# Rebalancing the hot-table and gathered-table split, with a smaller gather ring, six-wide transpose groups, two dot-product bank pairs and a reordered step schedule

A Trainium2 kernel in raw Bass, reviewed for correctness before it was run.

## The reference

~~~python
import numpy as np
import jax
import jax.numpy as jnp
def _softmax(x, axis=-1):
    return jax.nn.softmax(x, axis=axis)
def _gelu(x):
    return jax.nn.gelu(x, approximate=True)
def _silu(x):
    return jax.nn.silu(x)
def _sigmoid(x):
    return jax.nn.sigmoid(x)
def _layernorm(x, axis=-1, eps=1e-05):
    m = jnp.mean(x, axis=axis, keepdims=True)
    v = jnp.var(x, axis=axis, keepdims=True)
    return (x - m) / jnp.sqrt(v + eps)
def _scatter_add(tgt, idx, src, axis=0):
    return tgt.at[idx].add(src)
def _segment_sum(src, seg, n):
    return jax.ops.segment_sum(src, seg, n)
kernel_name = 'mk_dlrm_tower_d1_rec_r8_602d09'
def setup_inputs(seed: int=0):
    np.random.seed(seed)
    _w = jnp.asarray
    def _rec_inputs():
        import jax
        import jax.numpy as jnp
        _tk = jax.random.key(seed)
        dense_ctx = jax.random.normal(jax.random.fold_in(_tk, 190), (512, 16), jnp.float32)
        ids = jnp.stack([jax.random.randint(jax.random.fold_in(_tk, 200 + f), (512,), 0, v, jnp.int32) for f, v in enumerate([125000, 1000, 12500, 12500, 1250, 12500, 12500, 12500, 1250, 12500, 12500, 12500, 1000, 1000, 1250, 1000, 12500, 1000, 1250, 1000, 1000, 1000, 1000, 1000, 1000, 1000, 1000])], axis=1)
        tbl_0 = 0.05 * jax.random.normal(jax.random.fold_in(_tk, 500 + 0), (125000, 128), jnp.float32)
        tbl_1 = 0.05 * jax.random.normal(jax.random.fold_in(_tk, 500 + 1), (1000, 128), jnp.float32)
        tbl_2 = 0.05 * jax.random.normal(jax.random.fold_in(_tk, 500 + 2), (12500, 128), jnp.float32)
        tbl_3 = 0.05 * jax.random.normal(jax.random.fold_in(_tk, 500 + 3), (12500, 128), jnp.float32)
        tbl_4 = 0.05 * jax.random.normal(jax.random.fold_in(_tk, 500 + 4), (1250, 128), jnp.float32)
        tbl_5 = 0.05 * jax.random.normal(jax.random.fold_in(_tk, 500 + 5), (12500, 128), jnp.float32)
        tbl_6 = 0.05 * jax.random.normal(jax.random.fold_in(_tk, 500 + 6), (12500, 128), jnp.float32)
        tbl_7 = 0.05 * jax.random.normal(jax.random.fold_in(_tk, 500 + 7), (12500, 128), jnp.float32)
        tbl_8 = 0.05 * jax.random.normal(jax.random.fold_in(_tk, 500 + 8), (1250, 128), jnp.float32)
        tbl_9 = 0.05 * jax.random.normal(jax.random.fold_in(_tk, 500 + 9), (12500, 128), jnp.float32)
        tbl_10 = 0.05 * jax.random.normal(jax.random.fold_in(_tk, 500 + 10), (12500, 128), jnp.float32)
        tbl_11 = 0.05 * jax.random.normal(jax.random.fold_in(_tk, 500 + 11), (12500, 128), jnp.float32)
        tbl_12 = 0.05 * jax.random.normal(jax.random.fold_in(_tk, 500 + 12), (1000, 128), jnp.float32)
        tbl_13 = 0.05 * jax.random.normal(jax.random.fold_in(_tk, 500 + 13), (1000, 128), jnp.float32)
        tbl_14 = 0.05 * jax.random.normal(jax.random.fold_in(_tk, 500 + 14), (1250, 128), jnp.float32)
        tbl_15 = 0.05 * jax.random.normal(jax.random.fold_in(_tk, 500 + 15), (1000, 128), jnp.float32)
        tbl_16 = 0.05 * jax.random.normal(jax.random.fold_in(_tk, 500 + 16), (12500, 128), jnp.float32)
        tbl_17 = 0.05 * jax.random.normal(jax.random.fold_in(_tk, 500 + 17), (1000, 128), jnp.float32)
        tbl_18 = 0.05 * jax.random.normal(jax.random.fold_in(_tk, 500 + 18), (1250, 128), jnp.float32)
        tbl_19 = 0.05 * jax.random.normal(jax.random.fold_in(_tk, 500 + 19), (1000, 128), jnp.float32)
        tbl_20 = 0.05 * jax.random.normal(jax.random.fold_in(_tk, 500 + 20), (1000, 128), jnp.float32)
        tbl_21 = 0.05 * jax.random.normal(jax.random.fold_in(_tk, 500 + 21), (1000, 128), jnp.float32)
        tbl_22 = 0.05 * jax.random.normal(jax.random.fold_in(_tk, 500 + 22), (1000, 128), jnp.float32)
        tbl_23 = 0.05 * jax.random.normal(jax.random.fold_in(_tk, 500 + 23), (1000, 128), jnp.float32)
        tbl_24 = 0.05 * jax.random.normal(jax.random.fold_in(_tk, 500 + 24), (1000, 128), jnp.float32)
        tbl_25 = 0.05 * jax.random.normal(jax.random.fold_in(_tk, 500 + 25), (1000, 128), jnp.float32)
        tbl_26 = 0.05 * jax.random.normal(jax.random.fold_in(_tk, 500 + 26), (1000, 128), jnp.float32)
        _rk = jax.random.fold_in(_tk, 7)
        W_top1 = 0.0521996 * jax.random.normal(jax.random.fold_in(_tk, 801), (367, 512), jnp.float32)
        W_top2 = 0.0441942 * jax.random.normal(jax.random.fold_in(_tk, 802), (512, 256), jnp.float32)
        W_top3 = 0.0625 * jax.random.normal(jax.random.fold_in(_tk, 803), (256, 1), jnp.float32)
        b_top1 = jnp.zeros((512,), jnp.float32)
        b_top2 = jnp.zeros((256,), jnp.float32)
        return (dense_ctx, ids, tbl_0, tbl_1, tbl_2, tbl_3, tbl_4, tbl_5, tbl_6, tbl_7, tbl_8, tbl_9, tbl_10, tbl_11, tbl_12, tbl_13, tbl_14, tbl_15, tbl_16, tbl_17, tbl_18, tbl_19, tbl_20, tbl_21, tbl_22, tbl_23, tbl_24, tbl_25, tbl_26, W_top1, b_top1, W_top2, b_top2, W_top3)
    dense_ctx, ids, tbl_0, tbl_1, tbl_2, tbl_3, tbl_4, tbl_5, tbl_6, tbl_7, tbl_8, tbl_9, tbl_10, tbl_11, tbl_12, tbl_13, tbl_14, tbl_15, tbl_16, tbl_17, tbl_18, tbl_19, tbl_20, tbl_21, tbl_22, tbl_23, tbl_24, tbl_25, tbl_26, W_top1, b_top1, W_top2, b_top2, W_top3 = _rec_inputs()
    def _L0_rec_setup():
        import jax, jax.numpy as jnp
        import numpy as np
        def _tri_indices(num_feas):
            return np.array([i * num_feas + j for j in range(1, num_feas) for i in range(j)], dtype=np.int32)
        key = jax.random.key(seed)
        batch, num_feas, embed_dim = (2048, 27, 128)
        inputs = jax.random.normal(key, (batch, num_feas, embed_dim), dtype=jnp.float32)
        return {'inputs': inputs, 'num_feas': num_feas}
    _L0_rec_all = _L0_rec_setup()
    _L0_rec_in = {k: v for k, v in _L0_rec_all.items() if k in ()}
    del _L0_rec_all
    return {'dense_ctx': dense_ctx, 'ids': ids, 'tbl_0': tbl_0, 'tbl_1': tbl_1, 'tbl_2': tbl_2, 'tbl_3': tbl_3, 'tbl_4': tbl_4, 'tbl_5': tbl_5, 'tbl_6': tbl_6, 'tbl_7': tbl_7, 'tbl_8': tbl_8, 'tbl_9': tbl_9, 'tbl_10': tbl_10, 'tbl_11': tbl_11, 'tbl_12': tbl_12, 'tbl_13': tbl_13, 'tbl_14': tbl_14, 'tbl_15': tbl_15, 'tbl_16': tbl_16, 'tbl_17': tbl_17, 'tbl_18': tbl_18, 'tbl_19': tbl_19, 'tbl_20': tbl_20, 'tbl_21': tbl_21, 'tbl_22': tbl_22, 'tbl_23': tbl_23, 'tbl_24': tbl_24, 'tbl_25': tbl_25, 'tbl_26': tbl_26, 'W_top1': W_top1, 'b_top1': b_top1, 'W_top2': W_top2, 'b_top2': b_top2, 'W_top3': W_top3}
def reference(dense_ctx, ids, tbl_0, tbl_1, tbl_2, tbl_3, tbl_4, tbl_5, tbl_6, tbl_7, tbl_8, tbl_9, tbl_10, tbl_11, tbl_12, tbl_13, tbl_14, tbl_15, tbl_16, tbl_17, tbl_18, tbl_19, tbl_20, tbl_21, tbl_22, tbl_23, tbl_24, tbl_25, tbl_26, W_top1, b_top1, W_top2, b_top2, W_top3):
    import jax
    import jax.numpy as jnp
    def _L0_rec_ref(inputs, num_feas):
        import jax, jax.numpy as jnp
        import numpy as np
        def _tri_indices(num_feas):
            return np.array([i * num_feas + j for j in range(1, num_feas) for i in range(j)], dtype=np.int32)
        dot = jnp.einsum('bnd,bmd->bnm', inputs, inputs)
        idx = jnp.asarray(_tri_indices(num_feas))
        flat = dot.reshape(inputs.shape[0], num_feas * num_feas)
        return flat[:, idx]
    e = jnp.stack([tbl_0[ids[:, 0]], tbl_1[ids[:, 1]], tbl_2[ids[:, 2]], tbl_3[ids[:, 3]], tbl_4[ids[:, 4]], tbl_5[ids[:, 5]], tbl_6[ids[:, 6]], tbl_7[ids[:, 7]], tbl_8[ids[:, 8]], tbl_9[ids[:, 9]], tbl_10[ids[:, 10]], tbl_11[ids[:, 11]], tbl_12[ids[:, 12]], tbl_13[ids[:, 13]], tbl_14[ids[:, 14]], tbl_15[ids[:, 15]], tbl_16[ids[:, 16]], tbl_17[ids[:, 17]], tbl_18[ids[:, 18]], tbl_19[ids[:, 19]], tbl_20[ids[:, 20]], tbl_21[ids[:, 21]], tbl_22[ids[:, 22]], tbl_23[ids[:, 23]], tbl_24[ids[:, 24]], tbl_25[ids[:, 25]], tbl_26[ids[:, 26]]], axis=1)
    z = _L0_rec_ref(e, 27)
    z = z.reshape(z.shape[0], -1)
    h = jnp.concatenate([z, dense_ctx], axis=1)
    h = jnp.maximum(h @ W_top1 + b_top1, 0.0)
    h = jnp.maximum(h @ W_top2 + b_top2, 0.0)
    y = h @ W_top3
    return y
_drawn_inputs = setup_inputs
def setup_inputs(seed=0):
    import zlib
    import numpy as np
    out = dict(_drawn_inputs(seed))
    spreads = {'b_top1': (0.0, 0.1), 'b_top2': (0.0, 0.1)}
    factors = {}
    for name, (base, spread) in spreads.items():
        noise = np.random.default_rng([zlib.crc32(name.encode()), seed]).standard_normal(out[name].shape)
        drawn = base * np.exp(spread * noise) if base else spread * noise
        out[name] = jnp.asarray(drawn.astype(out[name].dtype))
    for name, factor in factors.items():
        out[name] = (out[name] * factor).astype(out[name].dtype)
    return out
~~~

## The kernel before

This version passed the check below.

~~~python
from contextlib import ExitStack
import numpy as np
import concourse.bass as bass
from concourse import mybir
P = 128
T = 4
B = T * P
F = 27
RING = F - 1
HALF = RING // 2
COLS = HALF + 1
DENSE = 16
H1, H2 = 512, 256
N1, N2 = H1 // P, H2 // P
KT = 4
LAST_K = 96
HOT = 13
CH = 8
PAIR = 2
ONEHOTS = 6
RAWS = 3
SPLITS = 4
PER = 4
GB = 8
SLOTS = 32
WARM = 4
V = [125000, 1000, 12500, 12500, 1250, 12500, 12500, 12500, 1250, 12500, 12500, 12500, 1000,
     1000, 1250, 1000, 12500, 1000, 1250, 1000, 1000, 1000, 1000, 1000, 1000, 1000, 1000]
ROWS = 1000
HOT_F = [f for f in range(F) if V[f] == ROWS][:HOT]
GAT_F = [f for f in range(F) if f not in HOT_F]
ORDER = GAT_F + HOT_F
NG = len(GAT_F)
GG = [list(range(a, min(a + PER, NG))) for a in range(0, NG, PER)]
PAIRS = [list(range(a, min(a + PAIR, HOT))) for a in range(0, HOT, PAIR)]
IDS = 3
BY_ACT = [2 if b == len(PAIRS) - 1 else 1 for b in range(len(PAIRS))]
BY_DVE = [CH - n for n in BY_ACT]
FIRST = [sum(BY_DVE[:b]) for b in range(len(PAIRS) + 1)]
GIVES = [[1, 3, n - 1] for n in BY_DVE]
def gives_until(u):
    b = max(x for x in range(len(PAIRS)) if FIRST[x] <= u)
    return sum(map(len, GIVES[:b])) + sum(c < u - FIRST[b] for c in GIVES[b]) + 1
F32 = mybir.dt.float32
F32R = mybir.dt.float32r
I32 = mybir.dt.int32
I16 = mybir.dt.int16
U32 = mybir.dt.uint32
ALU = mybir.AluOpType
ACT = mybir.ActivationFunctionType
STEPS = """
    hot 0 0, turn 0 0, hot 0 1, turn 0 1, hot 1 0, turn 0 2, turn 0 3, hot 1 1, turn 1 0, hot 2 0, turn 1 1,
    hot 2 1, turn 1 2, turn 1 3, hot 3 0, turn 2 0, hot 3 1, turn 2 1, hot 4 0, turn 2 2, turn 2 3, hot 4 1,
    hot 5 0, turn 3 0, turn 3 1, hot 5 1, hot 6 0, turn 3 2, hot 6 1, turn 3 3,
    dots 0 0, dots 0 1, dots 1 0, dots 1 1, l1 0, dots 2 0, dots 2 1, l2 0, l1 1, dots 3 0, dots 3 1,
    l3 0, l2 1, l1 2, l3 1, l2 2, l3 2, l1 3, l2 3, l3 3"""
STEPS = [(x.split()[0], *map(int, x.split()[1:])) for x in STEPS.split(",")]
TURNS = [x[1:] for x in STEPS if x[0] == "turn"]
def build(nc, ids, ids_hot, hot_rows, tables, dense, w1, w2, wb, consts, take_c, out):
    with ExitStack() as ctx:
        def sb(name, shape, dt=F32):
            return ctx.enter_context(nc.sbuf_tensor(name, shape, dt))
        def sem(name):
            return ctx.enter_context(nc.semaphore(name))
        ids_sb = sb("ids_sb", [P, T * F], I32)
        csb = sb("csb", [P, P + 2 * CH])
        mask = sb("mask", [P, HALF], I32)
        idsb = sb("idsb", [P, IDS, PAIR, B], I16)
        raw = sb("raw", [P, RAWS, CH * P])
        hi = sb("hi", [P, SPLITS, CH * P], F32R)
        lo = sb("lo", [P, SPLITS, CH * P], F32R)
        onehot = sb("onehot", [P, ONEHOTS, PAIR * B], F32R)
        away = sb("away", [P, PAIR * B])
        onehot_a = sb("onehot_a", [P, 2, PAIR * B], F32R)
        E = sb("E", [P, T, NG, P])
        eT = sb("eT", [P, B, SLOTS])
        G = sb("G", [P, KT, B])
        w1_sb = sb("w1_sb", [P, KT, H1])
        w2_sb = sb("w2_sb", [P, N1, H2])
        wb_sb = sb("wb_sb", [P, 2 * N2])
        h1 = raw[:, 0, :].rearrange("p (t n) -> p t n", t=2)
        h2 = raw[:, 1, 0:2 * H2].rearrange("p (t n) -> p t n", t=2)
        y = sb("y", [P, T])
        ident = csb[:, 0:P]
        ps = ctx.enter_context(nc.psum_tensor("ps", [P, 8, 512], F32))
        TURN, L1, L2, DOTS = 2, 0, 1, (4, 6, 2)
        ids_in, const_in, dense_in, w_in = sem("ids_in"), sem("const_in"), sem("dense_in"), sem("w_in")
        idsb_in = [sem(f"idsb_in{b}") for b in range(len(PAIRS))]
        raw_in = [sem(f"raw_in{k}") for k in range(HOT)]
        gathered = {(t, g): sem(f"gathered{t}_{g}") for t in range(T) for g in range(len(GG))}
        G_zero, pad_set = sem("G_zero"), sem("pad_set")
        hi_done, lo_done, ids_out = sem("hi_done"), sem("lo_done"), sem("ids_out")
        onehot_done, onehot_given = sem("onehot_done"), sem("onehot_given")
        away_done, onehot_a_done = sem("away_done"), sem("onehot_a_done")
        pair_done, hot_out = sem("pair_done"), sem("hot_out")
        turn_done, turn_out = sem("turn_done"), sem("turn_out")
        dots_done, base_out, dots_out = sem("dots_done"), sem("base_out"), sem("dots_out")
        l1_done, l1_out = sem("l1_done"), sem("l1_out")
        l2_done, l2_out = sem("l2_done"), sem("l2_out")
        l3_done, l3_out, stored = sem("l3_done"), sem("l3_out"), sem("stored")
        block = ctx.enter_context(nc.Block())
        def ids_bank(b):
            return 4 + 2 * (b % 2)
        def dots_bank(t, w):
            return DOTS[(2 * t + w) % 3]
        def spread(t, w, s, first, n):
            b0 = dots_bank(t, w)
            src = ps[32 * s:32 * s + F, b0:b0 + 2, 0:GB * 2 * F].rearrange("p b (g r j) -> p r j b g", r=2, j=F)
            return src[:, s % 2, first:first + 4 * (n - 1) + 1:4, :, :]
        def place(t, w, s, m, n):
            c0 = t * P + 32 * s + 2 * GB * w
            return G[32 * m:32 * m + F, 0:n, c0:c0 + 2 * GB].rearrange("p k (b g) -> p k b g", b=2)
        @block.sync
        def _(sp):
            sp.dma_start(ids_sb[:, :], ids).then_inc(ids_in, 16)
            for b in range(len(PAIRS)):
                k0, n = PAIRS[b][0], len(PAIRS[b])
                if b >= IDS:
                    sp.wait_ge(onehot_a_done, b - IDS + 1)
                if b:
                    sp.dma_start(idsb[:, b % IDS, 0:n, :],
                                 ids_hot[:, k0:k0 + n, :].to_broadcast([P, n, B])).then_inc(idsb_in[b], 16)
                for k in PAIRS[b]:
                    if k >= RAWS:
                        sp.wait_ge(lo_done, k - RAWS + 1)
                    sp.dma_start(raw[:, k % RAWS, :], hot_rows[:, k, :]).then_inc(raw_in[k], 16)
                if b == 2:
                    sp.wait_ge(G_zero, 1)
                    sp.dma_start(G[64:64 + DENSE + 1, KT - 1, :], dense).then_inc(dense_in, 16)
                    sp.dma_start(w1_sb[:, :, :], w1).then_inc(w_in, 16)
                    sp.dma_start(w2_sb[:, :, :], w2.rearrange("(k p) n -> p k n", p=P)).then_inc(w_in, 16)
                    sp.dma_start(wb_sb[:, :], wb).then_inc(w_in, 16)
                    sp.dma_start(mask[:, :], take_c).then_inc(w_in, 16)
            sp.wait_ge(l3_out, T)
            sp.dma_start(out.rearrange("(p t) f -> p (t f)", t=T), y[:, :]).then_inc(stored, 16)
            sp.wait_ge(stored, 16)
        @block.gpsimd
        def _(pool):
            pool.wait_ge(ids_in, 16)
            for t in range(T):
                for g, slots in enumerate(GG):
                    for slot in slots:
                        f = ORDER[slot]
                        pool.indirect_dma_start(
                            out=E[:, t, slot, :], out_offset=None, in_=tables[f],
                            in_offset=bass.IndirectOffsetOnAxis(
                                ap=ids_sb[:, t * F + f:t * F + f + 1].bitcast(U32), axis=0),
                        ).then_inc(gathered[t, g], 16)
        @block.tensor
        def _(pe):
            def hot(b, half):
                if half == 0 and b:
                    pe.wait_ge(hot_out, PAIR * b)
                for c in range(half * CH // 2, (half + 1) * CH // 2):
                    u = FIRST[b] + c
                    if c < BY_DVE[b]:
                        pe.wait_ge(onehot_done, u + 1)
                    elif c == BY_DVE[b]:
                        pe.wait_ge(onehot_a_done, b + 1)
                    for j, k in enumerate(PAIRS[b]):
                        if c == 0:
                            pe.wait_ge(lo_done, k + 1)
                        rows = slice(c * P, (c + 1) * P)
                        if c < BY_DVE[b]:
                            cols = onehot[:, u % ONEHOTS, j * B:(j + 1) * B]
                        else:
                            a = (c - BY_DVE[b]) * len(PAIRS[b]) + j
                            cols = onehot_a[:, b % 2, a * B:(a + 1) * B]
                        pe.matmul(ps[:, j, :], hi[:, k % SPLITS, rows], cols, start=(c == 0), stop=False)
                        mm = pe.matmul(ps[:, j, :], lo[:, k % SPLITS, rows], cols, start=False, stop=(c == CH - 1))
                    if c in GIVES[b]:
                        mm.then_inc(onehot_given, 1)
                    elif c == CH - 1:
                        mm.then_inc(pair_done, 1)
            def turn(t, g):
                i = TURNS.index((t, g))
                pe.wait_ge(gathered[t, g], 16 * len(GG[g]))
                if i >= 2:
                    pe.wait_ge(turn_out, i - 1)
                for q, slot in enumerate(GG[g]):
                    mm = pe.transpose(ps[:, TURN + i % 2, q * P:(q + 1) * P], E[:, t, slot, :], ident)
                mm.then_inc(turn_done, 1)
            def dots(t, w):
                if w == 0:
                    pe.wait_ge(turn_out, TURNS.index((t, len(GG) - 1)) + 1)
                    if t == 0:
                        pe.wait_ge(hot_out, HOT)
                        pe.wait_ge(pad_set, 1)
                v = 2 * t + w
                if v == 2:
                    pe.wait_ge(turn_out, len(TURNS))
                if v >= 3:
                    pe.wait_ge(dots_out, 4 * (v - 2))
                for g in range(2 * GB):
                    at = (g % GB) * 2 * F
                    for h in range(2):
                        c = t * P + 64 * h + 2 * (2 * GB * w + g)
                        mm = pe.matmul(ps[64 * h:64 * h + 64, dots_bank(t, w) + g // GB, at:at + 2 * F],
                                       eT[:, c:c + 2, :].rearrange("p s f -> p (s f)"), eT[:, c:c + 2, 0:F], start=True, stop=True)
                mm.then_inc(dots_done, 1)
            def layer1(t):
                if t == 0:
                    pe.wait_ge(w_in, 64)
                    pe.wait_ge(dense_in, 16)
                else:
                    pe.wait_ge(l1_out, t)
                pe.wait_ge(dots_out, 8 * (t + 1))
                for n in range(N1):
                    for k in range(KT):
                        rows = LAST_K if k == KT - 1 else P
                        mm = pe.matmul(ps[:, L1, n * P:(n + 1) * P], w1_sb[0:rows, k, n * P:(n + 1) * P],
                                       G[0:rows, k, t * P:(t + 1) * P], start=(n == 0 and k == 0),
                                       stop=(k == KT - 1), skip_group_check=True)
                mm.then_inc(l1_done, 1)
            def layer2(t):
                if t:
                    pe.wait_ge(l3_out, t)
                pe.wait_ge(l1_out, t + 1)
                for n in range(N2):
                    for k in range(N1):
                        mm = pe.matmul(ps[:, L2, n * P:(n + 1) * P], w2_sb[:, k, n * P:(n + 1) * P],
                                       h1[:, t % 2, k * P:(k + 1) * P], start=(n == 0 and k == 0),
                                       stop=(k == N1 - 1), skip_group_check=True)
                mm.then_inc(l2_done, 1)
            def layer3(t):
                pe.wait_ge(l2_out, t + 1)
                for k in range(N2):
                    mm = pe.matmul(ps[:, L2, H2:H2 + 1], h2[:, t % 2, k * P:(k + 1) * P],
                                   wb_sb[:, N2 + k:N2 + k + 1], start=(k == 0), stop=(k == N2 - 1))
                mm.then_inc(l3_done, 1)
            pe.wait_ge(G_zero, 1)
            for _ in range(WARM):
                pe.matmul(ps[:, 3, :], G[:, 0, 0:P], G[:, 0, :], start=True, stop=True)
            pe.wait_ge(const_in, 16)
            for kind, *x in STEPS:
                if kind == "hot":
                    hot(*x)
                elif kind == "turn":
                    turn(*x)
                elif kind == "dots":
                    dots(*x)
                elif kind == "l1":
                    layer1(*x)
                elif kind == "l2":
                    layer2(*x)
                else:
                    layer3(*x)
        @block.vector
        def _(dve):
            def low(k):
                dve.wait_ge(hi_done, k + 1)
                dve.tensor_tensor(lo[:, k % SPLITS, :], raw[:, k % RAWS, :],
                                  hi[:, k % SPLITS, :].bitcast(F32), ALU.subtract).then_inc(lo_done, 1)
            def columns(b, c):
                u, n = FIRST[b] + c, len(PAIRS[b])
                if c == 0:
                    dve.wait_ge(ids_out, b + 1)
                if u >= ONEHOTS:
                    dve.wait_ge(onehot_given, gives_until(u - ONEHOTS))
                dve.tensor_scalar(onehot[:, u % ONEHOTS, 0:n * B],
                                  ps[:, ids_bank(b):ids_bank(b) + n, :].rearrange("p k s -> p (k s)"),
                                  csb[:, P + c:P + c + 1], None, ALU.is_equal).then_inc(onehot_done, 1)
            dve.memset(G[:, :, :], 0.0).then_inc(G_zero, 1)
            dve.memset(eT[:, :, F:], 0.0).then_inc(pad_set, 1)
            dve.wait_ge(const_in, 16)
            for b in range(len(PAIRS)):
                for c in range(BY_DVE[b]):
                    columns(b, c)
                    if b == 0 and c < len(PAIRS[0]):
                        low(PAIRS[0][c])
                    if b + 1 < len(PAIRS) and c in (3, 5) and (c - 3) // 2 < len(PAIRS[b + 1]):
                        low(PAIRS[b + 1][(c - 3) // 2])
            dve.wait_ge(w_in, 64)
            for t in range(T):
                for w in range(2):
                    for s in range(4):
                        dve.wait_ge(base_out, 4 * (2 * t + w) + s + 1)
                        for m in range(4):
                            n = 4 if m == 0 else 3
                            op = dve.copy_predicated(
                                place(t, w, s, m, n),
                                mask[32 * m:32 * m + F, m:m + 4 * (n - 1) + 1:4].unsqueeze(2).unsqueeze(3)
                                .to_broadcast([F, n, 2, GB]), spread(t, w, s, m, n))
                        op.then_inc(dots_out, 1)
        @block.scalar
        def _(act):
            act.dma_start(idsb[:, 0, :, :], ids_hot[:, 0:PAIR, :].to_broadcast([P, PAIR, B])).then_inc(idsb_in[0], 16)
            act.dma_start(csb[:, :], consts).then_inc(const_in, 16)
            def indices(b):
                act.wait_ge(idsb_in[b], 16)
                if b >= 2:
                    act.wait_ge(onehot_done, FIRST[b - 1])
                n = len(PAIRS[b])
                act.copy(ps[:, ids_bank(b):ids_bank(b) + n, :], idsb[:, b % IDS, 0:n, :]).then_inc(ids_out, 1)
            def high(k):
                act.wait_ge(raw_in[k], 16)
                if k >= SPLITS:
                    act.wait_ge(pair_done, (k - SPLITS) // PAIR + 1)
                act.copy(hi[:, k % SPLITS, :], raw[:, k % RAWS, :]).then_inc(hi_done, 1)
            def columns(b):
                n = len(PAIRS[b])
                if b == 0:
                    act.wait_ge(const_in, 16)
                if b >= 2:
                    act.wait_ge(pair_done, b - 1)
                for x in range(BY_ACT[b]):
                    c = BY_DVE[b] + x
                    part = slice(x * n * B, (x + 1) * n * B)
                    act.activation(away[:, part], idsb[:, b % IDS, 0:n, :].rearrange("p k s -> p (k s)"), ACT.Abs,
                                   bias=csb[:, P + CH + c:P + CH + c + 1]).then_inc(away_done, 1)
                used = BY_ACT[b] * n * B
                act.wait_ge(away_done, sum(BY_ACT[:b + 1]))
                act.activation(onehot_a[:, b % 2, 0:used], away[:, 0:used], ACT.Relu, bias=1.0,
                               scale=-1.0).then_inc(onehot_a_done, 1)
            indices(0)
            high(0)
            high(1)
            indices(1)
            columns(0)
            high(2)
            high(3)
            for kind, a, b in ((*x, 0, 0)[:3] for x in STEPS):
                if kind == "hot" and b == 1:
                    if a + 2 < len(PAIRS):
                        indices(a + 2)
                    act.wait_ge(pair_done, a + 1)
                    for j, k in enumerate(PAIRS[a]):
                        act.copy(eT[:, :, NG + k], ps[:, j, :]).then_inc(hot_out, 1)
                    for k in range(SPLITS + PAIR * a, min(SPLITS + PAIR * (a + 1), HOT)):
                        high(k)
                    if a + 1 < len(PAIRS):
                        columns(a + 1)
                elif kind == "turn":
                    s0, ns = GG[b][0], len(GG[b])
                    i = TURNS.index((a, b))
                    act.wait_ge(turn_done, i + 1)
                    act.copy(eT[:, a * P:(a + 1) * P, s0:s0 + ns],
                             ps[:, TURN + i % 2, 0:ns * P].rearrange("p (f b) -> p b f", f=ns)).then_inc(turn_out, 1)
                elif kind == "dots":
                    act.wait_ge(dots_done, 2 * a + b + 1)
                    for s in range(4):
                        for m in range(4):
                            n = 4 if m < 2 else 3
                            op = act.copy(place(a, b, s, m, n), spread(a, b, s, HALF + m, n))
                        op.then_inc(base_out, 1)
                elif kind == "l1":
                    act.wait_ge(l1_done, a + 1)
                    act.activation(h1[:, a % 2, :], ps[:, L1, :], ACT.Relu).then_inc(l1_out, 1)
                elif kind == "l2":
                    act.wait_ge(l2_done, a + 1)
                    for n in range(N2):
                        op = act.activation(h2[:, a % 2, n * P:(n + 1) * P], ps[:, L2, n * P:(n + 1) * P],
                                            ACT.Relu, bias=wb_sb[:, n:n + 1])
                    op.then_inc(l2_out, 1)
                elif kind == "l3":
                    act.wait_ge(l3_done, a + 1)
                    act.copy(y[:, a:a + 1], ps[:, L2, H2:H2 + 1]).then_inc(l3_out, 1)
def column_mask():
    mask = np.zeros((4, 32, HALF), np.int32)
    for k in range(HALF):
        mask[:, k + 1:k + HALF + 1, k] = 1
    return mask.reshape(P, HALF)
def first_layer_rows():
    rows = np.full((32, COLS), -1)
    for k in range(HALF):
        for i in range(RING):
            if i != k:
                j = k if k + 1 <= i <= k + HALF else k + HALF
                a, b = sorted((ORDER[i], ORDER[j]))
                rows[i, k] = b * (b - 1) // 2 + a
    for i in range(RING):
        a, b = sorted((ORDER[i], ORDER[RING]))
        rows[i, HALF] = b * (b - 1) // 2 + a
    assert sorted(rows[rows >= 0]) == list(range(F * (F - 1) // 2))
    return rows
def kernel(**inputs):
    import concourse.bacc as bacc
    from concourse.bass_utils import run_bass_kernel_spmd
    W1 = np.asarray(inputs["W_top1"])
    rows = first_layer_rows()
    w1 = np.zeros((4, 32, KT, H1), W1.dtype)
    for k in range(COLS):
        used = rows[:, k] >= 0
        w1[k % 4, used.nonzero()[0], k // 4] = W1[rows[used, k]]
    w1[2, 0:DENSE, KT - 1] = W1[F * (F - 1) // 2:]
    w1[2, DENSE, KT - 1] = np.asarray(inputs["b_top1"])
    ids = np.asarray(inputs["ids"]).reshape(2, 2, P // 4, T, F).transpose(0, 2, 1, 3, 4)
    numbers = CH * np.arange(P)[:, None] + np.arange(CH)
    consts = np.concatenate([np.eye(P), numbers, -numbers], 1).astype(np.float32)
    hot_rows = np.zeros((HOT, P, CH * P), np.float32)
    for k, f in enumerate(HOT_F):
        hot_rows[k, 0:ROWS // CH] = np.asarray(inputs[f"tbl_{f}"]).reshape(ROWS // CH, CH * P)
    dense = np.ones((DENSE + 1, B), np.float32)
    dense[0:DENSE] = np.asarray(inputs["dense_ctx"]).reshape(P, T, DENSE).transpose(2, 1, 0).reshape(DENSE, B)
    arrays = {
        "ids": ids.reshape(P, T * F),
        "ids_hot": ids.reshape(P, T, F)[:, :, HOT_F].transpose(2, 1, 0).reshape(1, HOT, B).astype(np.int16),
        "hot_rows": hot_rows.transpose(1, 0, 2),
        "dense": dense,
        "w1": w1.reshape(P, KT, H1),
        "w2": inputs["W_top2"],
        "wb": np.concatenate([np.asarray(inputs["b_top2"]).reshape(N2, P).T,
                              np.asarray(inputs["W_top3"]).reshape(N2, P).T], 1),
        "consts": consts,
        "mask": column_mask(),
    }
    for f in GAT_F:
        arrays[f"tbl_{f}"] = inputs[f"tbl_{f}"]
    nc = bacc.Bacc("TRN2", target_bir_lowering=False, num_devices=1)
    aps = {}
    for name in arrays:
        a = arrays[name] = np.ascontiguousarray(arrays[name])
        aps[name] = nc.dram_tensor(f"in_{name}", a.shape, mybir.dt.from_np(a.dtype), kind="ExternalInput").ap()
    out = nc.dram_tensor("out", (B, 1), F32, kind="ExternalOutput").ap()
    build(nc, aps["ids"], aps["ids_hot"], aps["hot_rows"], {f: aps[f"tbl_{f}"] for f in GAT_F}, aps["dense"],
          aps["w1"], aps["w2"], aps["wb"], aps["consts"], aps["mask"], out)
    r = run_bass_kernel_spmd(nc, [{f"in_{n}": a for n, a in arrays.items()}], core_ids=[0])
    return r.results[0]["out"]
~~~

## The change

The change moves three 1000-row tables from the one-hot matmul path to the indirect gathers, leaving ten hot and seventeen gathered features. Gathered rows now live in a three-deep ring and are transposed six at a time through PSUM banks 2 and 3, while the dot products alternate between bank pairs 4–5 and 6–7. Scalar builds one or two one-hot chunks per pair, releasing each separately, and Vector takes over the last hot evacuation. The schedule overlaps later transposes with dots and layers, and the four final columns stay in PSUM until one closing copy.

~~~diff
--- before.py
+++ after.py
@@ -13,15 +13,15 @@
 H1, H2 = 512, 256
 N1, N2 = H1 // P, H2 // P
 KT = 4
 LAST_K = 96
-HOT = 13
+HOT = 10
 CH = 8
 PAIR = 2
 ONEHOTS = 6
 RAWS = 3
 SPLITS = 4
-PER = 4
+PER = 6
 GB = 8
 SLOTS = 32
 WARM = 4
 V = [125000, 1000, 12500, 12500, 1250, 12500, 12500, 12500, 1250, 12500, 12500, 12500, 1000,
@@ -33,12 +33,13 @@
 NG = len(GAT_F)
 GG = [list(range(a, min(a + PER, NG))) for a in range(0, NG, PER)]
 PAIRS = [list(range(a, min(a + PAIR, HOT))) for a in range(0, HOT, PAIR)]
 IDS = 3
-BY_ACT = [2 if b == len(PAIRS) - 1 else 1 for b in range(len(PAIRS))]
+ES = 3
+BY_ACT = [1 + b % 2 for b in range(len(PAIRS))]
 BY_DVE = [CH - n for n in BY_ACT]
 FIRST = [sum(BY_DVE[:b]) for b in range(len(PAIRS) + 1)]
-GIVES = [[1, 3, n - 1] for n in BY_DVE]
+GIVES = [[2, n - 1] for n in BY_DVE]
 def gives_until(u):
     b = max(x for x in range(len(PAIRS)) if FIRST[x] <= u)
     return sum(map(len, GIVES[:b])) + sum(c < u - FIRST[b] for c in GIVES[b]) + 1
 F32 = mybir.dt.float32
@@ -48,13 +49,12 @@
 U32 = mybir.dt.uint32
 ALU = mybir.AluOpType
 ACT = mybir.ActivationFunctionType
 STEPS = """
-    hot 0 0, turn 0 0, hot 0 1, turn 0 1, hot 1 0, turn 0 2, turn 0 3, hot 1 1, turn 1 0, hot 2 0, turn 1 1,
-    hot 2 1, turn 1 2, turn 1 3, hot 3 0, turn 2 0, hot 3 1, turn 2 1, hot 4 0, turn 2 2, turn 2 3, hot 4 1,
-    hot 5 0, turn 3 0, turn 3 1, hot 5 1, hot 6 0, turn 3 2, hot 6 1, turn 3 3,
-    dots 0 0, dots 0 1, dots 1 0, dots 1 1, l1 0, dots 2 0, dots 2 1, l2 0, l1 1, dots 3 0, dots 3 1,
-    l3 0, l2 1, l1 2, l3 1, l2 2, l3 2, l1 3, l2 3, l3 3"""
+    hot 0 0, turn 0 0, hot 0 1, turn 0 1, hot 1 0, turn 0 2, hot 1 1, turn 1 0, hot 2 0, turn 1 1, hot 2 1,
+    turn 1 2, hot 3 0, hot 3 1, turn 2 0, hot 4 0, hot 4 1, turn 2 1, dots 0 0, dots 0 1, turn 2 2, dots 1 0, dots 1 1,
+    l1 0, dots 2 0, l2 0, dots 2 1, l1 1, l3 0, turn 3 0, l2 1, turn 3 1, l1 2, l3 1, l2 2, turn 3 2,
+    dots 3 0, dots 3 1, l3 2, l1 3, l2 3, l3 3"""
 STEPS = [(x.split()[0], *map(int, x.split()[1:])) for x in STEPS.split(",")]
 TURNS = [x[1:] for x in STEPS if x[0] == "turn"]
 def build(nc, ids, ids_hot, hot_rows, tables, dense, w1, w2, wb, consts, take_c, out):
     with ExitStack() as ctx:
@@ -71,9 +71,9 @@
         lo = sb("lo", [P, SPLITS, CH * P], F32R)
         onehot = sb("onehot", [P, ONEHOTS, PAIR * B], F32R)
         away = sb("away", [P, PAIR * B])
         onehot_a = sb("onehot_a", [P, 2, PAIR * B], F32R)
-        E = sb("E", [P, T, NG, P])
+        E = sb("E", [P, ES, NG, P])
         eT = sb("eT", [P, B, SLOTS])
         G = sb("G", [P, KT, B])
         w1_sb = sb("w1_sb", [P, KT, H1])
         w2_sb = sb("w2_sb", [P, N1, H2])
@@ -82,28 +82,28 @@
         h2 = raw[:, 1, 0:2 * H2].rearrange("p (t n) -> p t n", t=2)
         y = sb("y", [P, T])
         ident = csb[:, 0:P]
         ps = ctx.enter_context(nc.psum_tensor("ps", [P, 8, 512], F32))
-        TURN, L1, L2, DOTS = 2, 0, 1, (4, 6, 2)
+        TURN, L1, L2, DOTS = 2, 0, 1, (4, 6)
         ids_in, const_in, dense_in, w_in = sem("ids_in"), sem("const_in"), sem("dense_in"), sem("w_in")
         idsb_in = [sem(f"idsb_in{b}") for b in range(len(PAIRS))]
         raw_in = [sem(f"raw_in{k}") for k in range(HOT)]
         gathered = {(t, g): sem(f"gathered{t}_{g}") for t in range(T) for g in range(len(GG))}
         G_zero, pad_set = sem("G_zero"), sem("pad_set")
         hi_done, lo_done, ids_out = sem("hi_done"), sem("lo_done"), sem("ids_out")
         onehot_done, onehot_given = sem("onehot_done"), sem("onehot_given")
         away_done, onehot_a_done = sem("away_done"), sem("onehot_a_done")
-        pair_done, hot_out = sem("pair_done"), sem("hot_out")
+        pair_done, hot_out, last_out = sem("pair_done"), sem("hot_out"), sem("last_out")
         turn_done, turn_out = sem("turn_done"), sem("turn_out")
         dots_done, base_out, dots_out = sem("dots_done"), sem("base_out"), sem("dots_out")
         l1_done, l1_out = sem("l1_done"), sem("l1_out")
         l2_done, l2_out = sem("l2_done"), sem("l2_out")
-        l3_done, l3_out, stored = sem("l3_done"), sem("l3_out"), sem("stored")
+        l3_done, y_out, stored = sem("l3_done"), sem("y_out"), sem("stored")
         block = ctx.enter_context(nc.Block())
         def ids_bank(b):
             return 4 + 2 * (b % 2)
         def dots_bank(t, w):
-            return DOTS[(2 * t + w) % 3]
+            return DOTS[w]
         def spread(t, w, s, first, n):
             b0 = dots_bank(t, w)
             src = ps[32 * s:32 * s + F, b0:b0 + 2, 0:GB * 2 * F].rearrange("p b (g r j) -> p r j b g", r=2, j=F)
             return src[:, s % 2, first:first + 4 * (n - 1) + 1:4, :, :]
@@ -115,12 +115,11 @@
             sp.dma_start(ids_sb[:, :], ids).then_inc(ids_in, 16)
             for b in range(len(PAIRS)):
                 k0, n = PAIRS[b][0], len(PAIRS[b])
                 if b >= IDS:
-                    sp.wait_ge(onehot_a_done, b - IDS + 1)
-                if b:
-                    sp.dma_start(idsb[:, b % IDS, 0:n, :],
-                                 ids_hot[:, k0:k0 + n, :].to_broadcast([P, n, B])).then_inc(idsb_in[b], 16)
+                    sp.wait_ge(onehot_a_done, sum(BY_ACT[:b - IDS + 1]))
+                sp.dma_start(idsb[:, b % IDS, 0:n, :],
+                             ids_hot[:, k0:k0 + n, :].to_broadcast([P, n, B])).then_inc(idsb_in[b], 16)
                 for k in PAIRS[b]:
                     if k >= RAWS:
                         sp.wait_ge(lo_done, k - RAWS + 1)
                     sp.dma_start(raw[:, k % RAWS, :], hot_rows[:, k, :]).then_inc(raw_in[k], 16)
@@ -130,20 +129,22 @@
                     sp.dma_start(w1_sb[:, :, :], w1).then_inc(w_in, 16)
                     sp.dma_start(w2_sb[:, :, :], w2.rearrange("(k p) n -> p k n", p=P)).then_inc(w_in, 16)
                     sp.dma_start(wb_sb[:, :], wb).then_inc(w_in, 16)
                     sp.dma_start(mask[:, :], take_c).then_inc(w_in, 16)
-            sp.wait_ge(l3_out, T)
+            sp.wait_ge(y_out, 1)
             sp.dma_start(out.rearrange("(p t) f -> p (t f)", t=T), y[:, :]).then_inc(stored, 16)
             sp.wait_ge(stored, 16)
         @block.gpsimd
         def _(pool):
             pool.wait_ge(ids_in, 16)
             for t in range(T):
+                if t >= ES:
+                    pool.wait_ge(turn_out, TURNS.index((t - ES, len(GG) - 1)) + 1)
                 for g, slots in enumerate(GG):
                     for slot in slots:
                         f = ORDER[slot]
                         pool.indirect_dma_start(
-                            out=E[:, t, slot, :], out_offset=None, in_=tables[f],
+                            out=E[:, t % ES, slot, :], out_offset=None, in_=tables[f],
                             in_offset=bass.IndirectOffsetOnAxis(
                                 ap=ids_sb[:, t * F + f:t * F + f + 1].bitcast(U32), axis=0),
                         ).then_inc(gathered[t, g], 16)
         @block.tensor
@@ -154,19 +155,18 @@
                 for c in range(half * CH // 2, (half + 1) * CH // 2):
                     u = FIRST[b] + c
                     if c < BY_DVE[b]:
                         pe.wait_ge(onehot_done, u + 1)
-                    elif c == BY_DVE[b]:
-                        pe.wait_ge(onehot_a_done, b + 1)
+                    else:
+                        pe.wait_ge(onehot_a_done, sum(BY_ACT[:b]) + c - BY_DVE[b] + 1)
                     for j, k in enumerate(PAIRS[b]):
                         if c == 0:
                             pe.wait_ge(lo_done, k + 1)
                         rows = slice(c * P, (c + 1) * P)
                         if c < BY_DVE[b]:
                             cols = onehot[:, u % ONEHOTS, j * B:(j + 1) * B]
                         else:
-                            a = (c - BY_DVE[b]) * len(PAIRS[b]) + j
-                            cols = onehot_a[:, b % 2, a * B:(a + 1) * B]
+                            cols = onehot_a[:, c - BY_DVE[b], j * B:(j + 1) * B]
                         pe.matmul(ps[:, j, :], hi[:, k % SPLITS, rows], cols, start=(c == 0), stop=False)
                         mm = pe.matmul(ps[:, j, :], lo[:, k % SPLITS, rows], cols, start=False, stop=(c == CH - 1))
                     if c in GIVES[b]:
                         mm.then_inc(onehot_given, 1)
@@ -174,24 +174,23 @@
                         mm.then_inc(pair_done, 1)
             def turn(t, g):
                 i = TURNS.index((t, g))
                 pe.wait_ge(gathered[t, g], 16 * len(GG[g]))
-                if i >= 2:
-                    pe.wait_ge(turn_out, i - 1)
+                if i:
+                    pe.wait_ge(turn_out, i)
                 for q, slot in enumerate(GG[g]):
-                    mm = pe.transpose(ps[:, TURN + i % 2, q * P:(q + 1) * P], E[:, t, slot, :], ident)
+                    mm = pe.transpose(ps[:, TURN + q // 4, q % 4 * P:(q % 4 + 1) * P], E[:, t % ES, slot, :], ident)
                 mm.then_inc(turn_done, 1)
             def dots(t, w):
                 if w == 0:
                     pe.wait_ge(turn_out, TURNS.index((t, len(GG) - 1)) + 1)
                     if t == 0:
-                        pe.wait_ge(hot_out, HOT)
+                        pe.wait_ge(hot_out, HOT - 1)
+                        pe.wait_ge(last_out, 1)
                         pe.wait_ge(pad_set, 1)
                 v = 2 * t + w
-                if v == 2:
-                    pe.wait_ge(turn_out, len(TURNS))
-                if v >= 3:
-                    pe.wait_ge(dots_out, 4 * (v - 2))
+                if v >= 2:
+                    pe.wait_ge(dots_out, 4 * (v - 1))
                 for g in range(2 * GB):
                     at = (g % GB) * 2 * F
                     for h in range(2):
                         c = t * P + 64 * h + 2 * (2 * GB * w + g)
@@ -213,9 +212,9 @@
                                        stop=(k == KT - 1), skip_group_check=True)
                 mm.then_inc(l1_done, 1)
             def layer2(t):
                 if t:
-                    pe.wait_ge(l3_out, t)
+                    pe.wait_ge(l2_out, t)
                 pe.wait_ge(l1_out, t + 1)
                 for n in range(N2):
                     for k in range(N1):
                         mm = pe.matmul(ps[:, L2, n * P:(n + 1) * P], w2_sb[:, k, n * P:(n + 1) * P],
@@ -224,14 +223,14 @@
                 mm.then_inc(l2_done, 1)
             def layer3(t):
                 pe.wait_ge(l2_out, t + 1)
                 for k in range(N2):
-                    mm = pe.matmul(ps[:, L2, H2:H2 + 1], h2[:, t % 2, k * P:(k + 1) * P],
+                    mm = pe.matmul(ps[:, L2, H2 + t:H2 + t + 1], h2[:, t % 2, k * P:(k + 1) * P],
                                    wb_sb[:, N2 + k:N2 + k + 1], start=(k == 0), stop=(k == N2 - 1))
                 mm.then_inc(l3_done, 1)
             pe.wait_ge(G_zero, 1)
             for _ in range(WARM):
-                pe.matmul(ps[:, 3, :], G[:, 0, 0:P], G[:, 0, :], start=True, stop=True)
+                pe.matmul(ps[:, TURN, :], G[:, 0, 0:P], G[:, 0, :], start=True, stop=True)
             pe.wait_ge(const_in, 16)
             for kind, *x in STEPS:
                 if kind == "hot":
                     hot(*x)
@@ -269,8 +268,10 @@
                     if b == 0 and c < len(PAIRS[0]):
                         low(PAIRS[0][c])
                     if b + 1 < len(PAIRS) and c in (3, 5) and (c - 3) // 2 < len(PAIRS[b + 1]):
                         low(PAIRS[b + 1][(c - 3) // 2])
+            dve.wait_ge(pair_done, len(PAIRS))
+            dve.tensor_copy(eT[:, :, NG + HOT - 1], ps[:, 1, :]).then_inc(last_out, 1)
             dve.wait_ge(w_in, 64)
             for t in range(T):
                 for w in range(2):
                     for s in range(4):
@@ -283,9 +284,8 @@
                                 .to_broadcast([F, n, 2, GB]), spread(t, w, s, m, n))
                         op.then_inc(dots_out, 1)
         @block.scalar
         def _(act):
-            act.dma_start(idsb[:, 0, :, :], ids_hot[:, 0:PAIR, :].to_broadcast([P, PAIR, B])).then_inc(idsb_in[0], 16)
             act.dma_start(csb[:, :], consts).then_inc(const_in, 16)
             def indices(b):
                 act.wait_ge(idsb_in[b], 16)
                 if b >= 2:
@@ -300,19 +300,15 @@
             def columns(b):
                 n = len(PAIRS[b])
                 if b == 0:
                     act.wait_ge(const_in, 16)
-                if b >= 2:
-                    act.wait_ge(pair_done, b - 1)
                 for x in range(BY_ACT[b]):
                     c = BY_DVE[b] + x
-                    part = slice(x * n * B, (x + 1) * n * B)
-                    act.activation(away[:, part], idsb[:, b % IDS, 0:n, :].rearrange("p k s -> p (k s)"), ACT.Abs,
+                    act.activation(away[:, 0:n * B], idsb[:, b % IDS, 0:n, :].rearrange("p k s -> p (k s)"), ACT.Abs,
                                    bias=csb[:, P + CH + c:P + CH + c + 1]).then_inc(away_done, 1)
-                used = BY_ACT[b] * n * B
-                act.wait_ge(away_done, sum(BY_ACT[:b + 1]))
-                act.activation(onehot_a[:, b % 2, 0:used], away[:, 0:used], ACT.Relu, bias=1.0,
-                               scale=-1.0).then_inc(onehot_a_done, 1)
+                    act.wait_ge(away_done, sum(BY_ACT[:b]) + x + 1)
+                    act.activation(onehot_a[:, x, 0:n * B], away[:, 0:n * B], ACT.Relu, bias=1.0,
+                                   scale=-1.0).then_inc(onehot_a_done, 1)
             indices(0)
             high(0)
             high(1)
             indices(1)
@@ -324,8 +320,10 @@
                     if a + 2 < len(PAIRS):
                         indices(a + 2)
                     act.wait_ge(pair_done, a + 1)
                     for j, k in enumerate(PAIRS[a]):
+                        if k == HOT - 1:
+                            continue
                         act.copy(eT[:, :, NG + k], ps[:, j, :]).then_inc(hot_out, 1)
                     for k in range(SPLITS + PAIR * a, min(SPLITS + PAIR * (a + 1), HOT)):
                         high(k)
                     if a + 1 < len(PAIRS):
@@ -334,9 +332,10 @@
                     s0, ns = GG[b][0], len(GG[b])
                     i = TURNS.index((a, b))
                     act.wait_ge(turn_done, i + 1)
                     act.copy(eT[:, a * P:(a + 1) * P, s0:s0 + ns],
-                             ps[:, TURN + i % 2, 0:ns * P].rearrange("p (f b) -> p b f", f=ns)).then_inc(turn_out, 1)
+                             ps[:, TURN:TURN + 2, :].rearrange("p k (f b) -> p b (k f)", b=P)[:, :, 0:ns]
+                             ).then_inc(turn_out, 1)
                 elif kind == "dots":
                     act.wait_ge(dots_done, 2 * a + b + 1)
                     for s in range(4):
                         for m in range(4):
@@ -351,11 +350,10 @@
                     for n in range(N2):
                         op = act.activation(h2[:, a % 2, n * P:(n + 1) * P], ps[:, L2, n * P:(n + 1) * P],
                                             ACT.Relu, bias=wb_sb[:, n:n + 1])
                     op.then_inc(l2_out, 1)
-                elif kind == "l3":
-                    act.wait_ge(l3_done, a + 1)
-                    act.copy(y[:, a:a + 1], ps[:, L2, H2:H2 + 1]).then_inc(l3_out, 1)
+            act.wait_ge(l3_done, T)
+            act.copy(y[:, :], ps[:, L2, H2:H2 + T]).then_inc(y_out, 1)
 def column_mask():
     mask = np.zeros((4, 32, HALF), np.int32)
     for k in range(HALF):
         mask[:, k + 1:k + HALF + 1, k] = 1
~~~

## The check

The check is the build for the chip, then a run in the instruction-level simulator with its race detector on. The run must end, and the outputs must be finite and agree with the reference within bounds. The ways it can end:

A. it passes
B. a data race: two accesses to the same memory (SBUF, PSUM or DRAM) that nothing orders, a PSUM bank conflict among them
C. a semaphore race: a wait that different increments can meet, or an increment or clear that is not ordered with a wait and can change what the wait sees
D. deadlock or hang: instructions wait on each other for ever, whether the build finds the cycle, the simulator stops, or the run times out
E. NaN or inf turns up in an output or on the way
F. wrong values: finite, but they differ from the reference by more than the check allows
G. a read of memory that was never written or still holds another tile's data, or an access out of bounds
H. the build refuses the kernel: no space, an operand or instruction that the hardware rules do not allow, or a check of the builder such as low-precision accumulation
I. the chip stops the program with an error

## The review, before the run

**Constants.** There are five full pairs. `BY_ACT` is [1,2,1,2,1], `BY_DVE` is [7,6,7,6,7] and `FIRST` is [0,7,13,20,26,33]. `NG` is 17, with groups of 6, 6 and 5. `STEPS` holds 10 hot, 12 turn, 8 dots and four of each layer.

**`away`, the least trusted place.** For odd pairs, Scalar runs Abs, wait, Relu, Abs, wait, Relu through the same `away[:, 0:n * B]`. `act.wait_ge(away_done, sum(BY_ACT[:b]) + x + 1)` covers Relu's read after Abs. No wait on `onehot_a_done` separates Relu x=0's read from Abs x=1's write. In the old code the `pair_done` chain separated successive uses, so the earlier pass does not vouch for this. It is a write after read on one in-order engine: the later write follows the earlier reads down the same pipe. The Trainium skill's VectorE page reports the measured same-engine hazard as read-after-write, and that one is guarded. A detector that also demands a semaphore here would report B.

**`onehot_a`.** Slot x is shared by all pairs that have a chunk x. `columns(a + 1)` follows `act.wait_ge(pair_done, a + 1)`, so the removed wait was redundant. PE's thresholds are 1; 2, 3; 4; 5, 6; 7, matching the increments.

**`onehot` ring.** Gives fall at c=2 and at the last Vector chunk. A slot is rewritten six chunks later, and its give is at most three chunks after its use, so Vector never waits for a chunk it has yet to produce.

**`idsb`.** Reloads at b=3 and b=4 wait for `onehot_a_done` 1 and 3, which end `columns(0)` and `columns(1)`. `indices` ran earlier on the same engine.

**`hi`, `lo`, `raw`.** `high(8)` and `high(9)` run in step hot 2 1. Their `low` calls run at c=3 and c=5 of pair 3, which has six Vector chunks. `raw` 9 waits for `lo_done` 7, produced during pair 2. There is no cycle.

**`E` ring.** Tile 3 reuses slot 0 after `turn_out` reaches 3, so all tile-0 transposes and their copies are over. PE waits for the full 96 or 80 on `gathered`.

**Banks 2 and 3.** `pe.wait_ge(turn_out, i)` fully serialises the turns. Strides 512 and 4×128 let `(k f)` merge, and `0:ns` reads only written columns, also for the group of five.

**Hot evacuation.** `hot_out` reaches 9, matching `HOT - 1`. Vector copies bank 1 while Scalar copies bank 0, then `last_out` gates the dots. Slot 26 interleaves with Scalar's `eT` writes without sharing bytes. The accepted `G` writes interleaved in the same way.

**Dots banks.** PE has seen `onehot_done` 33 before banks 4–7 change role. From v=2, `dots_out >= 4 * (v - 1)` means v-2 is fully read, by Scalar as well, since Vector waits on `base_out`. Concurrent Scalar and Vector reads of one bank stay in different quadrants, as before.

**Layers.** `l1 2` and `l1 3` follow `l2 0` and `l2 1`; `l2 2` and `l2 3` follow `l3 0` and `l3 1`. Both halves of `h1` and `h2` are therefore free when rewritten. Every PE write to bank 1 after an `l2` waits for that tile's `l2_out`, so Scalar never reads the bank during a PE write.

**Kept outputs.** Column 256+t stays in bank 1 through later `start=True` matmuls. The skill's PSUM page says such a start clears written-bits, not data. The dots already relied on this, with many starts per bank before a read. `l3_done` reaches 4 and `y_out` reaches 1.

**Step order.** Scalar follows the PE's order. Each PE wait on Scalar refers to an earlier step, and Vector follows base order. No wait points forward.

**Space.** Allocations total about 201,300 bytes per partition, under the roughly 208 KiB that the skill's SBUF page gives, and below the old version.

**Values.** `w1` rows, slots and `hot_rows` all derive from `ORDER` and `HOT_F`, so the new split is consistent. The arithmetic is unchanged.

Chances: A 0.74, B 0.13, C 0.02, D 0.03, E 0.01, F 0.02, G 0.01, H 0.03, I 0.01.

Forecast: A.

## The result

The version failed with a data race.

~~~text
RaceCondition: Single-core race (core 0)
WRITE(away) without proper synchronization with prior op READ(away) which is Activation instruction #17, but this WRITE is only synchronized with Activation instructions through #16.
Prior Instruction I-1288 : ACT Activation wait:S[away_done]>=2 out=[dt.float32r@onehot_a_set:[[2048, 128], [1, 1024]]] in=[dt.float32@away_set:[[1024, 128], [1, 1024]], 1, -1, 0] func=ActivationFunctionType.Relu  update:S[onehot_a_done]++1
Current Instruction I-1289 : ACT Activation out=[dt.float32@away_set:[[1024, 128], [1, 1024]]] in=[dt.int16@idsb_set+1024:[[3072, 128], [1, 1024]], dt.float32@csb_set+143:[[144, 128], [1, 1]], 1, 0] func=ActivationFunctionType.Abs  update:S[away_done]++1
~~~

## The repair

A later version passed the same check. Against the failing version:

~~~diff
--- before.py
+++ after.py
@@ -302,10 +302,12 @@
                 if b == 0:
                     act.wait_ge(const_in, 16)
                 for x in range(BY_ACT[b]):
-                    c = BY_DVE[b] + x
+                    c, before = BY_DVE[b] + x, sum(BY_ACT[:b]) + x
+                    if before:
+                        act.wait_ge(onehot_a_done, before)
                     act.activation(away[:, 0:n * B], idsb[:, b % IDS, 0:n, :].rearrange("p k s -> p (k s)"), ACT.Abs,
                                    bias=csb[:, P + CH + c:P + CH + c + 1]).then_inc(away_done, 1)
-                    act.wait_ge(away_done, sum(BY_ACT[:b]) + x + 1)
+                    act.wait_ge(away_done, before + 1)
                     act.activation(onehot_a[:, x, 0:n * B], away[:, 0:n * B], ACT.Relu, bias=1.0,
                                    scale=-1.0).then_inc(onehot_a_done, 1)
             indices(0)
~~~

## Why

**The lines.** In `columns(b)` of the Scalar block, the change makes every chunk use one scratch area:

- `act.activation(away[:, 0:n * B], ..., ACT.Abs, ...)` writes `away`.
- `act.activation(onehot_a[:, x, 0:n * B], away[:, 0:n * B], ACT.Relu, ...)` reads it back.

Where `BY_ACT[b]` is 2, the loop runs Abs, Relu, Abs, Relu. The only wait inside it is `act.wait_ge(away_done, sum(BY_ACT[:b]) + x + 1)`. It orders each Relu after the Abs before it. Nothing but program order puts the second Abs after the first Relu.

**Which trip.** `BY_ACT` is [1,2,1,2,1] and `BY_DVE` is [7,6,7,6,7].

- The reported Relu has `wait:S[away_done]>=2`. For b=1, x=0 the threshold is 1 + 0 + 1 = 2.
- The reported Abs reads its bias at `csb_set+143`. The bias column is P + CH + c = 128 + 8 + c, so c = 7. For b=1 that is `BY_DVE[1]` + 1, hence x=1.
- Its input is `idsb_set+1024`, which is slot 1 of `idsb` (one slot is 2 × 512 elements), used by b=1 and b=4; the Relu's threshold and the consecutive ids I-1288 and I-1289 settle b=1.

So the pair of instructions is the Relu of pair 1, x=0, and the Abs of pair 1, x=1. Both cover the same 1024 columns of `away`. The printed Abs carries no wait, and the message says its ordering stops at #16, one short of the Relu, #17. That #16 is the Abs of x=0, covered by `away_done`, is an inference.

**Why not earlier.** Between pair 0 and pair 1 the reuse is ordered. PE's last chunk of pair 0 waits for `onehot_a_done` 1, the same chunk raises `pair_done`, and Scalar waits for `pair_done` 1 before `columns(1)`. Two chunks inside one pair have no such round trip.

The old code put two chunks side by side through `part` and read both with one Relu. That fitted because only its last pair had two chunks, and that pair held one table: 2 × 1 × 512 columns. The new odd pairs hold two tables and would need 2048 columns, while `away` has 1024.

**The repair.** The working lines are `before = sum(BY_ACT[:b]) + x` and `act.wait_ge(onehot_a_done, before)` ahead of the Abs.

- For b=1, x=1, `before` is 2. Only the Relu of b=1, x=0 brings `onehot_a_done` to 2.
- For b=3, x=1, `before` is 5, and the same holds. That trip had the same gap; the run stopped at the first.
- For the first chunks of pairs 1 to 4, `before` is 1, 3, 4 and 6. The `pair_done` chain already implied those.

The wait cannot close a cycle, since the Relu stands earlier on the same engine and waits only for an Abs earlier still. `if before:` skips the first use of all, where nothing has been read yet. Rewriting the Relu's wait as `before + 1` leaves its value unchanged, and folding `c` into one assignment is style.

The repair adds a completion wait between the read and the overwrite, so it orders the two accesses rather than hiding them. The rest of the kernel is the same, so its passing run shows that no other part of the change fails this check.

**Not settled.** Neither run shows wrong data from this overlap. Widening `away` to give each chunk its own half would remove the in-pair reuse; this was not run.

## On a chip

Nothing shown settles harm on a chip. The skill's pages call Scalar's queue strict FIFO and say back-to-back activations overlap by about 93 ns, but the same-engine hazard they report as measured is read-after-write, not this write-after-read. If the Abs did overtake the Relu's reads, chunk 6's one-hot columns would be built from chunk 7's distances; that is reasoning from the code, not run.

## The review in hindsight

The review named the exact place and then chose another letter. It called `away` the least trusted place, stated that no wait on `onehot_a_done` separates Relu x=0's read from Abs x=1's write, and added that a detector demanding a semaphore "would report B".

The step that went wrong is "It is a write after read on one in-order engine: the later write follows the earlier reads down the same pipe." That assumed the race detector takes program order on one engine as ordering for a write after a read. No line of the code supported the assumption, and the review itself had noted that "the earlier pass does not vouch for this".

The code pointed the other way. The loop already makes Scalar wait on `away_done`, a semaphore Scalar itself raises, so program order alone was not being trusted there for the read after the write. In the passing version every later reuse of `away` lay behind `pair_done`. The change made the first reuse without a semaphore, and a chance of 0.13 for B was too low for a gap that nothing closed.

The other checks agree with the repaired run.

## What to carry to other kernels

When a change makes a scratch buffer serve several trips in a row on one engine, look for a wait on the reader's semaphore before the next write; a wait that covers only write-then-read leaves the reuse open. Here the simulator's race detector did not accept program order on Scalar as ordering for a write after a read. A longer chain through another engine may order the reuse between outer trips and be missing between inner ones, so trace both.
